# A change to a kernel

A Trainium2 kernel in raw Bass. Each change is traced through the code before it is run; then its result is given, and at the end why.

## The inputs

The reference program's inputs, by name, type and shape:

~~~text
L0_attn_x: float32 [1, 1024, 256]
L0_attn_w_qkv: float32 [256, 768]
L0_attn_w_g: float32 [256, 256]
L0_attn_w_proj: float32 [256, 256]
L0_attn_gn_weight: float32 [256]
L0_attn_gn_bias: float32 [256]
L0_ffn_gate_w: float32 [256, 768]
L0_ffn_up_w: float32 [256, 768]
L0_ffn_down_w: float32 [768, 256]
L0_ffn_gate_scale: float32 [768]
L0_ffn_up_scale: float32 [768]
L0_ffn_down_scale: float32 [256]
~~~

## The kernel

This version passes the check below. Parts that the changes do not touch are left out, as marked.

~~~python
from contextlib import ExitStack
import numpy as np
import concourse.bass as bass
from concourse import mybir
F32, F32R, F16, U32 = mybir.dt.float32, mybir.dt.float32r, mybir.dt.float16, mybir.dt.uint32
ALU = mybir.AluOpType
ACT = mybir.ActivationFunctionType
AX = mybir.AxisListType
P = 128
T, C, I = 1024, 256, 768
H, D = 16, 16
NT = T // P
KC = C // P
NI = I // P
TH = 4
GT = TH * P
NG = NT // TH
HG = 4
EPS = 1e-5
EXP_BITS, HALF_BIT = 0x7F800000, 0x00400000
LIFT = 2.0 ** 20
GRID_MIN = 1.5 * 2.0 ** -6
W_SCALE = 1.125 * 2.0 ** 119
H_SCALE = 2.0 ** -90
F_SCALE = 2.0 ** -60
GRID_SLOTS = 3
X_ROOTS = 3
NORM_ON_ACT = [0, 1, 2, 3, 4, 5, 6, 7]
CUTS = [0, 128, 384, 768]
PIECES = [(m, a, b) for a, b in zip(CUTS, CUTS[1:]) for m in ("gate", "up")] + [("down", 0, 3), ("down", 3, 6)]
SUB_ON_POOL = [0, 1, 2, 4, 5, 6, 7]
def subs(n):
    on_pool = sum(q < n for q in SUB_ON_POOL)
    return n - on_pool, on_pool
PRODUCTS = ([(g, i) for g in range(NG) for i in range(3)] + [(g, i) for g in range(NG) for i in range(3, NI)]
            + [(g, i) for g in range(NG, 2 * NG) for i in range(NI)])
PIECES_NEEDED = [2, 4, 4, 6, 6, 6]
REST_ON_POOL = [3, 4, 9, 10]
FUSE_SLOTS = 4
SG_SLOTS = 4
WARM_UP = 3
def rests(n):
    on_pool = sum(j < n for j in REST_ON_POOL)
    return n - on_pool, on_pool
def norms(n):
    on_act = sum(t < n for t in NORM_ON_ACT)
    return n - on_act, on_act
def products_until(g, i):
    return PRODUCTS.index((g, i)) + 1
# ... lines 50 to 63 left out
def masks():
    p = np.arange(P)
    return np.concatenate([
        np.eye(P), p[:, None] <= p[None, :], p[:, None] // D == p[None, :] // D,
        (p[:, None] // D) % 2 == np.arange(2)[None, :],
    ], 1).astype(np.float32)
def macaron(nc, x, w_qkv, w_g, w_proj, gn_w, gn_b, gate_w, up_w, down_w, gate_s, up_s, down_s,
            rotation_t, mask_t, out):
    with ExitStack() as ctx:
        def sb(name, shape, dt=F32):
            return ctx.enter_context(nc.sbuf_tensor(name, shape, dt))
        def sem(name):
            return ctx.enter_context(nc.semaphore(name))
# ... lines 77 to 106 left out
        rot = sb("rot", [P, 2, 2 * C])
# ... lines 108 to 128 left out
        early = 2 * KC * I // (2 * C)
        ident, causal, own = msk[:, 0:P], msk[:, P:2 * P], msk[:, 2 * P:3 * P]
        gate_col, up_col = vec[:, 0:NI], vec[:, NI:2 * NI]
        gnw_col, gnb_col = vec[:, 2 * NI:2 * NI + KC], vec[:, 2 * NI + KC:2 * NI + 2 * KC]
        v_own = [v2[:, b].rearrange("p (a e) w -> p a (e w)", e=2).rearrange("p a (u w) -> p a u w", w=D)[:, :, 0::3]
                 for b in range(2)]
        def piece(base, q):
            m, a, b = PIECES[q]
            if m == "down":
                return base[:, a * C:b * C].rearrange("p (k n) -> p k n", k=b - a)
            return base.rearrange("p (k n) -> p k n", k=KC)[:, :, a:b]
        def packed(ring, q):
            m, a, b = PIECES[q]
            k, n = (b - a, C) if m == "down" else (KC, b - a)
            return ring[:, q % GRID_SLOTS, 0:k * n].rearrange("p (k n) -> p k n", k=k)
        bank = [ctx.enter_context(nc.psum_tensor(f"bank{i}", [P, 512], F32)) for i in range(8)]
        turn = [(bank[0], bank[1])] * 2 + [(bank[1], bank[2]), (bank[5], bank[6])]
        pairs = [[(bank[2], bank[3]), (bank[4], bank[5])], [(bank[1], bank[2]), (bank[3], bank[4])]]
        downs = [bank[6], bank[7]] * TH + [bank[i] for i in (7, 0, 7, 0, 7, 0, 5, 6)]
        b_y, b_kv, b_qk, b_vg = bank[0][:, 0:C], bank[0][:, C:2 * C], bank[1], bank[2]
        b_sc = bank[3:7]
        b_qkT, b_turn = b_sc[0], b_sc[1]
        b_turned_y = [bank[7]] * (NT - 1) + [bank[5]]
        b_gn = [bank[7]] * (NT - 2) + [bank[6], bank[0]]
        x_in = [sem(f"x_in{n}") for n in range(3)]
        ident_in, mask_in, rows_in, ds_in = sem("ident_in"), sem("mask_in"), sem("rows_in"), sem("ds_in")
        raw_in = [sem(f"raw_in{q}") for q in range(len(PIECES))]
        wqkv_in, wg_in, wp_in, early_in, late_in, stored = (
            sem(n) for n in ("wqkv_in", "wg_in", "wp_in", "early_in", "late_in", "stored"))
        exp_done, clip_done, added, sub_dve, sub_pool, w_ready = (
            sem(n) for n in ("exp_done", "clip_done", "added", "sub_dve", "sub_pool", "w_ready"))
        shift_done, h_act, minus_done, high_taken = (sem(n) for n in ("shift_done", "h_act", "minus_done", "high_taken"))
        vec_turned, vec_done, ds_done, const_done, v_zero = (
            sem(n) for n in ("vec_turned", "vec_done", "ds_done", "const_done", "v_zero"))
        stats_done, aggr_done, ve_done, rstd_done, h_done, turned = (
            sem(n) for n in ("stats_done", "aggr_done", "ve_done", "rstd_done", "h_done", "turned"))
        hhi_done, hlo_done, gate_done, up_done, silu_done, fuse_done, fhi_done, flo_dve = (
            sem(n) for n in ("hhi_done", "hlo_done", "gate_done", "up_done", "silu_done", "fuse_done",
                             "fhi_done", "flo_dve"))
        flo_pool = sem("flo_pool")
        down_done, yd_done, x1_done, out_done = (sem(n) for n in ("down_done", "yd_done", "x1_done", "out_done"))
        h2_done, qk_done, rc_done, rs_done, rot_done, vg_done, v_done, sg_done = (
            sem(n) for n in ("h2_done", "qk_done", "rc_done", "rs_done", "rot_done", "vg_done", "v_done", "sg_done"))
        qk_turned, qk_copied, qT_copied = (sem(n) for n in ("qk_turned", "qk_copied", "qT_copied"))
        sc_done, sc_masked, y_done, kv_done, kvm_done, state_done = (
            sem(n) for n in ("sc_done", "sc_masked", "y_done", "kv_done", "kvm_done", "state_done"))
        yT_done, y_turned, wsum_done, wv_done, gd_done, gsq_done, gvar_done, gve_done, grstd_done, gn_done = (
            sem(n) for n in ("yT_done", "y_turned", "wsum_done", "wv_done", "gd_done", "gsq_done", "gvar_done", "gve_done",
                             "grstd_done", "gn_done"))
        gn_turned, ga_done, go_done, proj_done, x2_done = (
# ... lines 179 to 182 left out
        def roots_until(n):
            return next(i for i, (a, b) in enumerate(root_groups) if a <= n < b) + 1
# ... lines 185 to 191 left out
            def load_piece(q):
                m, a, b = PIECES[q]
                src = w_dram[m][:, a:b, :] if m == "down" else w_dram[m][:, :, a:b]
                sp.dma_start(piece(raws[m], q), src).then_inc(raw_in[q], 16)
# ... lines 196 to 221 left out
        def _(pool):
            def subtract(q):
                pool.wait_ge(added, q + 1)
                pool.tensor_tensor(packed(grid, q), piece(raws[PIECES[q][0]], q), packed(grid, q),
                                   ALU.subtract).then_inc(sub_pool, 1)
            def roots(i):
                a, b = root_groups[i]
                pool.wait_ge(aggr_done, b)
                pool.tensor_scalar(ve[:, a:b], mv[:, a:b, 1], EPS, None, ALU.add).then_inc(ve_done, 1)
                pool.wait_ge(ve_done, i + 1)
                pool.tensor_tensor(rstd[:, a:b], ve[:, a:b], neg_half[:, 0:b - a], ALU.pow).then_inc(rstd_done, 1)
            def rest_f(j):
                pool.wait_ge(fhi_done, j + 1)
                g, i = PRODUCTS[j]
                pool.tensor_tensor(flo[:, g % NG, i, :], fuse[:, j % FUSE_SLOTS, :], fhi[:, g % NG, i, :].bitcast(F32),
                                   ALU.subtract).then_inc(flo_pool, 1)
            def add_down(t):
                pool.wait_ge(yd_done, t + 1)
                pool.tensor_tensor(x1[:, t, :], yd[:, t % 2, :], xt[:, t, :], ALU.add).then_inc(x1_done, 1)
            def group_roots(c):
                pool.wait_ge(gvar_done, c + 1)
                if c >= 1:
                    pool.wait_ge(grstd_done, c)
                pool.tensor_scalar(gve[:, :], gvar[:, :], 1.0 / D, EPS, ALU.mult, ALU.add).then_inc(gve_done, 1)
                pool.wait_ge(gve_done, c + 1)
                if c >= 2:
                    pool.wait_ge(gn_done, c - 1)
                pool.tensor_tensor(grstd[:, c % 2], gve[:, :], neg_half[:, :], ALU.pow).then_inc(grstd_done, 1)
            def add_state(c):
                pool.wait_ge(kvm_done, c + 1)
                if c >= 2:
                    pool.wait_ge(state_done, c - 1)
                    pool.wait_ge(gn_done, c - 1)
                pool.wait_ge(y_done, c)
                pool.tensor_tensor(state[:, (c + 1) % 2], state[:, c % 2], kvm[:, :, :], ALU.add).then_inc(state_done, 1)
            pool.memset(neg_half[:, :], -0.5).then_inc(const_done, 1)
            pool.memset(v2[:, :, :, :], 0.0).then_inc(v_zero, 1)
            pool.wait_ge(const_done, 1)
            roots(0)
            roots(1)
            subtract(0)
            subtract(1)
            subtract(2)
            roots(2)
            subtract(4)
            subtract(5)
# ... lines 268 to 270 left out
            subtract(7)
            rest_f(9)
            add_down(0)
            add_down(1)
            roots(X_ROOTS)
            roots(X_ROOTS + 1)
            rest_f(10)
            add_down(2)
            add_down(3)
            roots(X_ROOTS + 2)
            roots(X_ROOTS + 3)
            add_down(4)
            add_down(5)
            add_down(6)
            add_down(7)
            add_state(1)
            roots(X_ROOTS + 4)
            for c in range(2, 5):
                group_roots(c - 2)
                add_state(c)
                roots(X_ROOTS + c + 3)
            group_roots(3)
            add_state(5)
            group_roots(4)
            roots(X_ROOTS + 8)
            roots(X_ROOTS + 9)
            add_state(6)
            group_roots(NT - 3)
            group_roots(NT - 2)
            group_roots(NT - 1)
            roots(X_ROOTS + NT + 2)
            roots(X_ROOTS + NT + 3)
        @block.scalar
        def _(act):
            def to_weights(q):
                if q in SUB_ON_POOL:
                    act.wait_ge(sub_pool, subs(q + 1)[1])
                else:
                    act.wait_ge(sub_dve, subs(q + 1)[0])
                nc.scalar.activation(piece(wr[PIECES[q][0]][:, :], q), packed(grid, q), ACT.Copy,
                                     scale=W_SCALE).then_inc(w_ready, 1)
            def norm_act(n):
                act.wait_ge(shift_done, roots_until(n))
                if n >= TH:
                    act.wait_ge(turned, n - TH + 1)
                nc.scalar.activation(h[:, n % TH, :], xt[:, n, :], ACT.Identity, scale=rstd[:, n:n + 1],
                                     bias=shift[:, n:n + 1]).then_inc(h_act, 1)
            def negative_ident():
                act.wait_ge(ident_in, 16)
                nc.scalar.activation(minus[:, :], ident, ACT.Copy, scale=-1.0 / H_SCALE).then_inc(minus_done, 1)
            def low_h(g, k):
                act.wait_ge(high_taken, KC * (g // NG) + k + 1)
                if g >= NG:
                    act.wait_ge(up_done, NG * NI)
                nc.scalar.activation(hlo[:, k, g % NG, :], turn[g][k][:, :], ACT.Copy, scale=H_SCALE).then_inc(hlo_done, 1)
            def turned_vectors():
                act.wait_ge(vec_turned, 1)
                nc.scalar.activation(vec[:, 0:NI], bank[7][:, 0:NI], ACT.Copy, scale=1.0 / (W_SCALE * H_SCALE))
                nc.scalar.activation(vec[:, NI:2 * NI], bank[7][:, NI:2 * NI], ACT.Copy,
                                     scale=F_SCALE / (W_SCALE * H_SCALE))
                nc.scalar.activation(vec[:, 2 * NI:], bank[7][:, 2 * NI:2 * NI + 2 * KC], ACT.Copy).then_inc(vec_done, 1)
            def half_scale():
                act.wait_ge(ds_in, 16)
                nc.scalar.activation(ds[:, :], ds[:, :], ACT.Copy, scale=0.5 / (W_SCALE * F_SCALE)).then_inc(ds_done, 1)
            def split_h(g, k):
                act.wait_ge(turned, (g if g < NG else g + NG) * TH + TH)
                if g >= NG:
                    act.wait_ge(up_done, NG * NI)
                nc.scalar.activation(hhi[:, k, g % NG, :], turn[g][k][:, :], ACT.Copy, scale=H_SCALE).then_inc(hhi_done, 1)
            def silu(j):
                if j == 0:
                    act.wait_ge(vec_done, 1)
                act.wait_ge(gate_done, j + 1)
                if j >= 2:
                    act.wait_ge(fuse_done, j - 1)
                i = PRODUCTS[j][1]
                nc.scalar.activation(gact[:, j % 2, :], pairs[j // (NG * NI)][j % 2][0][:, :], ACT.Silu,
                                     scale=gate_col[:, i:i + 1]).then_inc(silu_done, 1)
            def split_f(j):
                act.wait_ge(fuse_done, j + 1)
                if j >= NG * NI:
                    act.wait_ge(down_done, NT)
                g, i = PRODUCTS[j]
                nc.scalar.activation(fhi[:, g % NG, i, :], fuse[:, j % FUSE_SLOTS, :], ACT.Copy).then_inc(fhi_done, 1)
            def copy_h2(c):
                act.wait_ge(turned, NT + c + 1)
                if c >= 2:
                    act.wait_ge(qk_done, c - 1)
                    act.wait_ge(vg_done, c - 1)
                nc.scalar.activation(h2[:, c % 2, :, :], b_turn[:, 0:C].rearrange("p (k t) -> p k t", k=KC),
                                     ACT.Copy).then_inc(h2_done, 1)
            def copy_v(c):
                act.wait_ge(vg_done, c + 1)
                if c == 0:
                    act.wait_ge(v_zero, 1)
                if c >= 2:
                    act.wait_ge(kv_done, c - 1)
                    act.wait_ge(y_done, c - 1)
                nc.scalar.activation(v_own[c % 2], b_vg[:, 0:C].rearrange("p (a e w) -> p a e w", e=2, w=D),
                                     ACT.Copy).then_inc(v_done, 1)
                if c >= SG_SLOTS:
                    act.wait_ge(go_done, c - SG_SLOTS + 1)
                nc.scalar.activation(sg[:, c % SG_SLOTS, :, :], b_vg[:, C:2 * C].rearrange("p (k t) -> p k t", k=KC),
                                     ACT.Silu).then_inc(sg_done, 1)
            def copy_qk(c):
                act.wait_ge(qk_turned, c + 1)
                if c == 0:
                    act.wait_ge(mask_in, 16)
                if c >= 1:
                    act.wait_ge(sc_done, c)
                q_src, k_src = (b_qkT[:, a:a + C].rearrange("p (k t) -> p k t", k=KC) for a in (0, C))
                nc.scalar.activation(kT[:, :, :], k_src, ACT.Copy)
                for m in range(2):
                    last = nc.scalar.activation(qM[:, :, m, :], q_src, ACT.Copy, scale=msk[:, 3 * P + m:3 * P + m + 1])
                last.then_inc(qk_copied, 1)
                if c >= 2:
                    act.wait_ge(y_done, c - 1)
                nc.scalar.activation(qT[:, c % 2], q_src, ACT.Copy).then_inc(qT_copied, 1)
            def copy_y(c):
                act.wait_ge(y_done, c + 1)
                if c >= 2:
                    act.wait_ge(y_turned, c - 1)
                nc.scalar.activation(yT[:, c % 2, :, :], b_y.rearrange("p (k t) -> p k t", k=KC),
                                     ACT.Copy).then_inc(yT_done, 1)
            def take_y(c):
                act.wait_ge(y_turned, c + 1)
                if c >= 1:
                    act.wait_ge(gvar_done, c)
                nc.scalar.activation(gsq[:, :], b_turned_y[c][:, 0:C], ACT.Square).then_inc(gsq_done, 1)
                if c >= 2:
                    act.wait_ge(gn_done, c - 1)
                nc.scalar.activation(gd[:, c % 2], b_turned_y[c][:, 0:C], ACT.Copy).then_inc(gd_done, 1)
            def affine(c):
                act.wait_ge(gn_turned, c + 1)
                if c >= 1:
                    act.wait_ge(go_done, c)
                for k in range(KC):
                    last = nc.scalar.activation(ga[:, k, :], b_gn[c][:, C + k * P:C + (k + 1) * P], ACT.Identity,
                                                scale=gnw_col[:, k:k + 1], bias=gnb_col[:, k:k + 1])
                last.then_inc(ga_done, 1)
# ... lines 411 to 453 left out
            silu(8)
            split_f(6)
            silu(9)
            split_f(7)
            silu(10)
            split_f(8)
            to_weights(7)
            split_f(9)
            split_f(10)
            silu(11)
            split_f(11)
            copy_h2(0)
            copy_v(0)
            copy_h2(1)
            copy_qk(0)
            copy_h2(2)
            copy_qk(1)
            copy_v(1)
            copy_y(0)
            copy_h2(3)
            copy_qk(2)
            take_y(0)
            copy_y(1)
            copy_v(2)
            for c in range(2, 5):
                copy_h2(c + 2)
                copy_v(c + 1)
                affine(c - 2)
                copy_qk(c + 1)
                take_y(c - 1)
                copy_y(c)
            copy_h2(7)
            copy_v(6)
            affine(3)
            copy_qk(6)
            take_y(4)
            copy_y(5)
            copy_qk(7)
            affine(4)
            copy_v(7)
            copy_y(6)
            c, j0 = NT - 1, NG * NI
            take_y(c - 2)
            split_h(2, 0)
            split_h(2, 1)
            low_h(2, 0)
            low_h(2, 1)
            take_y(c - 1)
            copy_y(c)
            take_y(c)
            silu(j0)
            affine(c - 2)
            silu(j0 + 1)
            affine(c - 1)
            silu(j0 + 2)
# ... lines 509 to 533 left out
        def _(dve):
            def grid_step(q):
                dve.wait_ge(raw_in[q], 16)
                if q >= GRID_SLOTS:
                    dve.wait_ge(w_ready, q - GRID_SLOTS + 1)
                dve.tensor_scalar(packed(grid, q).bitcast(U32), piece(raws[PIECES[q][0]], q).bitcast(U32),
                                  EXP_BITS, HALF_BIT, ALU.bitwise_and, ALU.bitwise_or).then_inc(exp_done, 1)
            def grid_clip(q):
                dve.wait_ge(exp_done, q + 1)
                dve.tensor_scalar(packed(grid, q), packed(grid, q), GRID_MIN, LIFT, ALU.max, ALU.mult).then_inc(clip_done, 1)
            def grid_add(q):
                dve.wait_ge(clip_done, q + 1)
                w = piece(raws[PIECES[q][0]], q)
                dve.tensor_tensor(w, w, packed(grid, q), ALU.add).then_inc(added, 1)
            def subtract(q):
                dve.wait_ge(added, q + 1)
                dve.tensor_tensor(packed(grid, q), piece(raws[PIECES[q][0]], q), packed(grid, q),
                                  ALU.subtract).then_inc(sub_dve, 1)
            def shift_rows(g):
                a, b = root_groups[g]
                dve.wait_ge(rstd_done, g + 1)
                dve.scalar_tensor_tensor(out=shift[:, a:b], in0=mv[:, a:b, 0], scalar=-1.0, in1=rstd[:, a:b],
                                         op0=ALU.mult, op1=ALU.mult).then_inc(shift_done, 1)
            def tile_stats(n):
                if n < NT:
                    dve.wait_ge(x_in[min(n // 2, 2)], 16)
                elif n < 2 * NT:
                    dve.wait_ge(x1_done, n - NT + 1)
                else:
                    dve.wait_ge(x2_done, n - 2 * NT + 1)
                src = xt if n < NT else x1
                dve.bn_stats(stats[:, n, :], src[:, n % NT, :]).then_inc(stats_done, 1)
            def mean_var(n):
                dve.wait_ge(stats_done, n + 1)
                dve.bn_aggr(mv[:, n, :], stats[:, n, :]).then_inc(aggr_done, 1)
            def norm_stats(a, b):
                for n in range(a, b):
                    tile_stats(n)
                for n in range(a, b):
                    mean_var(n)
            def norm_tile(n):
                dve.wait_ge(rstd_done, roots_until(n))
                if n >= TH:
                    dve.wait_ge(turned, n - TH + 1)
                src = xt if n < NT else x1
                dve.tensor_scalar(h[:, n % TH, :], src[:, n % NT, :], mv[:, n, 0:1], rstd[:, n:n + 1],
                                  ALU.subtract, ALU.mult).then_inc(h_done, 1)
            def norm(a, b):
                for n in range(a, b):
                    norm_tile(n)
            def rest_h(g, k):
                dve.wait_ge(hhi_done, KC * g + k + 1)
                if g >= NG:
                    dve.wait_ge(up_done, NG * NI)
                dve.scalar_tensor_tensor(out=hlo[:, k, g % NG, :], in0=turn[g][k][:, :], scalar=H_SCALE,
                                         in1=hhi[:, k, g % NG, :].bitcast(F32), op0=ALU.mult,
                                         op1=ALU.subtract).then_inc(hlo_done, 1)
            def fuse_up(j):
                dve.wait_ge(up_done, j + 1)
# ... lines 593 to 602 left out
                dve.scalar_tensor_tensor(out=fuse[:, j % FUSE_SLOTS, :], in0=pairs[j // (NG * NI)][j % 2][1][:, :], scalar=up_col[:, i:i + 1],
                                         in1=gact[:, j % 2, :], op0=ALU.mult, op1=ALU.mult).then_inc(fuse_done, 1)
            def rest_f(j):
                dve.wait_ge(fhi_done, j + 1)
                if j >= NG * NI:
                    dve.wait_ge(down_done, NT)
                g, i = PRODUCTS[j]
                dve.tensor_tensor(flo[:, g % NG, i, :], fuse[:, j % FUSE_SLOTS, :], fhi[:, g % NG, i, :].bitcast(F32),
                                  ALU.subtract).then_inc(flo_dve, 1)
            def scale_down(d):
                dve.wait_ge(down_done, d + 1)
                if d == 0:
                    dve.wait_ge(ds_done, 1)
                if 2 <= d < NT + 2:
                    dve.wait_ge(x1_done, min(d - 1, NT))
                if d >= NT + 2:
                    dve.wait_ge(out_done, d - NT - 1)
                dve.tensor_tensor(yd[:, d % 2, :], downs[d][:, 0:C], ds[:, :], ALU.mult).then_inc(yd_done, 1)
            def add_down(d):
                dve.wait_ge(yd_done, d + 1)
                dve.tensor_tensor(xt[:, d - NT, :], yd[:, d % 2, :], x1[:, d - NT, :], ALU.add).then_inc(out_done, 1)
            def rotate_parts(c):
                dve.wait_ge(qk_done, c + 1)
                if c == 0:
                    dve.wait_ge(early_in, 16)
                if c == early:
                    dve.wait_ge(late_in, 16)
                if c >= 1:
                    dve.wait_ge(rot_done, 2 * c)
                src = b_qk[:, :].rearrange("p (i e) -> p i e", e=2)
                for a, dst, done in ((0, rc, rc_done), (C, rs, rs_done)):
                    dve.tensor_tensor(dst[:, :].rearrange("p (i e) -> p i e", e=2), src,
                                      rotation[:, c, a:a + C].unsqueeze(2).to_broadcast([P, C, 2]), ALU.mult).then_inc(done, 1)
            def rotate(c):
                dve.wait_ge(rc_done, c + 1)
                dve.wait_ge(rs_done, c + 1)
                if c >= 2:
                    dve.wait_ge(kv_done, c - 1)
                    dve.wait_ge(qk_turned, c - 1)
                rc2, rs2 = (t[:, :].rearrange("p (i e) -> p i e", e=2) for t in (rc, rs))
                ro = rot[:, c % 2, :].rearrange("p (i e) -> p i e", e=2)
                dve.tensor_tensor(ro[:, :, 0], rc2[:, :, 0], rs2[:, :, 1], ALU.subtract).then_inc(rot_done, 1)
                dve.tensor_tensor(ro[:, :, 1], rc2[:, :, 1], rs2[:, :, 0], ALU.add).then_inc(rot_done, 1)
            def mask_scores(c, r):
                dve.wait_ge(sc_done, c + 1)
                if c >= 1:
                    dve.wait_ge(y_done, c)
                dve.tensor_tensor(sc[:, r].rearrange("p k m t -> p (k m) t"),
                                  b_sc[r][:, :].rearrange("p (g t) -> p g t", t=P),
                                  causal.unsqueeze(1).to_broadcast([P, 2 * KC, P]), ALU.mult).then_inc(sc_masked, 1)
            def mask_kv(c):
                if c == 0:
                    dve.wait_ge(mask_in, 16)
                dve.wait_ge(kv_done, c + 1)
                if c >= 2:
                    dve.wait_ge(state_done, c - 1)
                dst = kvm[:, :, :] if c else state[:, 1]
                dve.tensor_tensor(dst, b_kv.rearrange("p (k d) -> p k d", k=KC),
                                  own.unsqueeze(1).to_broadcast([P, KC, P]), ALU.mult).then_inc(kvm_done, 1)
            def per_head(t):
                return t.rearrange("p (h d) -> p h d", h=H)
            def center_values():
                wv = wqkv[:, :, 2 * C:3 * C].rearrange("p k (h d) -> p k h d", h=H)
                dve.wait_ge(wqkv_in, 16)
                dve.tensor_reduce(wsum[:, :, :], wv, AX.X, ALU.add).then_inc(wsum_done, 1)
                dve.wait_ge(wsum_done, 1)
                for k in range(KC):
                    last = dve.scalar_tensor_tensor(out=wv[:, k], in0=wsum[:, k].unsqueeze(2).to_broadcast([P, H, D]),
                                                    scalar=-1.0 / D, in1=wv[:, k], op0=ALU.mult, op1=ALU.add)
                last.then_inc(wv_done, 1)
            def group_var(c):
                dve.wait_ge(gsq_done, c + 1)
                if c >= 1:
                    dve.wait_ge(gve_done, c)
                dve.tensor_reduce(gvar[:, :], per_head(gsq[:, :]), AX.X, ALU.add).then_inc(gvar_done, 1)
            def group_norm(c):
                dve.wait_ge(grstd_done, c + 1)
                dve.wait_ge(gd_done, c + 1)
                if c >= 1:
                    dve.wait_ge(gn_turned, c)
                dve.tensor_tensor(per_head(gn[:, :]), per_head(gd[:, c % 2]),
                                  grstd[:, c % 2].unsqueeze(2).to_broadcast([P, H, D]), ALU.mult).then_inc(gn_done, 1)
            def gated(c):
                dve.wait_ge(ga_done, c + 1)
                dve.wait_ge(sg_done, c + 1)
                if c >= 1:
                    dve.wait_ge(proj_done, c)
                dve.tensor_tensor(go[:, :, :], ga[:, :, :], sg[:, c % SG_SLOTS, :, :], ALU.mult).then_inc(go_done, 1)
            def add_proj(c):
                dve.wait_ge(proj_done, c + 1)
                dve.tensor_tensor(x1[:, c, :], b_gn[c][:, C:2 * C], x1[:, c, :], ALU.add).then_inc(x2_done, 1)
# ... lines 694 to 771 left out
            center_values()
            rotate_parts(0)
            scale_down(4)
            tile_stats(11)
            rotate(0)
            norm_tile(NT + 2)
            mean_var(11)
            norm_tile(11)
            scale_down(5)
            scale_down(6)
            rotate_parts(1)
            mask_scores(0, 0)
            mask_scores(0, 1)
            rotate(1)
            mask_scores(0, 2)
            mask_scores(0, 3)
            mask_kv(0)
            rotate_parts(2)
            rotate(2)
            mask_scores(1, 0)
            mask_scores(1, 1)
            scale_down(7)
            mask_scores(1, 2)
            mask_kv(1)
            mask_scores(1, 3)
            tile_stats(12)
            mean_var(12)
            norm_tile(12)
            for c in range(2, 5):
                group_var(c - 2)
                rotate_parts(c + 1)
                mask_scores(c, 0)
                mask_scores(c, 1)
                rotate(c + 1)
                if c >= 3:
                    add_proj(c - 3)
                group_norm(c - 2)
                mask_kv(c)
                mask_scores(c, 2)
                mask_scores(c, 3)
                norm_stats(NT + c + 3, NT + c + 4)
                gated(c - 2)
                norm_tile(NT + c + 3)
            rotate_parts(6)
            group_var(3)
            mask_scores(5, 0)
            mask_scores(5, 1)
            tile_stats(16)
            mask_kv(5)
            rotate(6)
            mask_scores(5, 2)
            add_proj(2)
            group_norm(3)
            mask_scores(5, 3)
            tile_stats(17)
            rotate_parts(7)
            mean_var(16)
            mean_var(17)
            tile_stats(18)
            gated(3)
            group_var(4)
            rotate(7)
            mask_scores(6, 0)
            mean_var(18)
            mask_scores(6, 1)
            mask_scores(6, 2)
            add_proj(3)
            mask_kv(6)
            group_norm(4)
            mask_scores(6, 3)
            tile_stats(19)
            norm_tile(16)
            mean_var(19)
            norm_tile(17)
            gated(4)
            norm_tile(18)
            norm_tile(19)
            c, j0 = NT - 1, NG * NI
            mask_scores(c, 0)
            group_var(c - 2)
            mask_scores(c, 1)
            mask_scores(c, 2)
            mask_scores(c, 3)
            group_var(c - 1)
            add_proj(c - 3)
            group_norm(c - 2)
            group_var(c)
            tile_stats(2 * NT + 4)
            group_norm(c - 1)
            mean_var(2 * NT + 4)
# ... lines 862 to 917 left out
            add_down(NT + 6)
            scale_down(NT + 7)
            add_down(NT + 7)
        @block.tensor
        def _(pe):
            def keep_busy(n):
                for _ in range(n):
                    pe.matmul(bank[6][:, 0:C], zeros[:, 0:P], zeros[:, 0:C], start=True, stop=True)
            def turn_h(g):
                n0 = (g if g < NG else g + NG) * TH
                if g == 1:
                    pe.wait_ge(hlo_done, KC)
                if g == 2:
                    pe.wait_ge(rs_done, NT)
                    pe.wait_ge(sg_done, NT)
                if g == 3:
                    pe.wait_ge(gd_done, NT)
                    pe.wait_ge(x2_done, NT - 1)
                for t in range(TH):
                    if g == 0 and t >= 2:
                        keep_busy(1)
                    if n0 + t in NORM_ON_ACT:
                        pe.wait_ge(h_act, norms(n0 + t + 1)[1])
                    else:
                        pe.wait_ge(h_done, norms(n0 + t + 1)[0])
                    for k in range(KC):
                        mm = pe.matmul(turn[g][k][:, t * P:(t + 1) * P], h[:, (n0 + t) % TH, k * P:(k + 1) * P], ident,
                                       is_transpose=True, start=(t == 0), stop=True, skip_group_check=True)
                    mm.then_inc(turned, 1)
            def take_high(g, k):
                pe.wait_ge(minus_done, 1)
                pe.wait_ge(hhi_done, KC * g + k + 1)
                pe.matmul(turn[g][k][:, :], minus[:, :], hhi[:, k, g % NG, :], start=False, stop=True,
                          skip_group_check=True).then_inc(high_taken, 1)
            def first_gate_up():
                for half in (hhi, hlo):
                    for k in range(KC):
                        if half is hhi:
                            take_high(0, k)
                        else:
                            pe.wait_ge(hlo_done, k + 1)
                        for m in ("gate", "up"):
                            if half is hhi and k == 0:
# ... lines 961 to 963 left out
                            if half is hlo and k == KC - 1:
                                mm.then_inc(gate_done if m == "gate" else up_done, 1)
            def gate_up(j, parts=("gate", "up")):
                g, i = PRODUCTS[j]
                if i == 0:
                    pe.wait_ge(hhi_done, KC * (g + 1))
                if j == NG * NI:
                    pe.wait_ge(hlo_done, KC * (NG + 1))
                elif j == NG * NI + 1:
                    pe.wait_ge(sc_masked, HG * NT)
                for m in parts:
                    if g < NG:
                        pe.wait_ge(w_ready, PIECES_NEEDED[i] - (m == "gate"))
                    if j >= 2:
                        pe.wait_ge(silu_done if m == "gate" else fuse_done, j - 1)
                    dst = pairs[g // NG][j % 2][m == "up"]
                    for half in (hhi, hlo):
                        if half is hlo:
                            pe.wait_ge(hlo_done, KC * (g + 1))
                        for k in range(KC):
                            mm = pe.matmul(dst[:, :], wr[m][:, k * I + i * P:k * I + (i + 1) * P], half[:, k, g % NG, :],
                                           start=(k == 0 and half is hhi), stop=(k == KC - 1 and half is hlo))
                    mm.then_inc(gate_done if m == "gate" else up_done, 1)
            def down(d, first=0, last=NI):
                g, t = divmod(d, TH)
                n = products_until(g, last - 1)
                pe.wait_ge(flo_dve, rests(n)[0])
                pe.wait_ge(flo_pool, rests(n)[1])
                if d == 0:
                    pe.wait_ge(w_ready, len(PIECES) - 1 if last <= NI // 2 else len(PIECES))
                if first == 0:
                    if d == 1:
                        pe.wait_ge(vec_done, 1)
                    elif 2 <= d < NT or NT + 2 <= d < NT + 6:
                        pe.wait_ge(yd_done, d - 1)
                    elif d == NT:
                        pe.wait_ge(gd_done, NT - 1)
                        pe.wait_ge(x2_done, NT - 2)
                    elif d == NT + 1:
                        pe.wait_ge(x2_done, NT)
                    elif d >= NT + 6:
                        pe.wait_ge(hlo_done, 2 * NG * KC)
                for i in range(first, last):
                    for half in (fhi, flo):
                        mm = pe.matmul(downs[d][:, 0:C], half[:, g % NG, i, t * P:(t + 1) * P],
                                       wr["down"][:, i * C:(i + 1) * C],
                                       start=(i == 0 and half is fhi), stop=(i == NI - 1 and half is flo))
                if last == NI:
                    mm.then_inc(down_done, 1)
            def turn_h2(c):
                pe.wait_ge(h_done, norms(NT + c + 1)[0])
                if c == 0:
                    pe.wait_ge(silu_done, NG * NI)
                elif c == 1:
                    pe.wait_ge(h2_done, 1)
                else:
                    pe.wait_ge(sc_masked, HG * (c - 2) + 2)
                for k in range(KC):
                    mm = pe.transpose(b_turn[:, k * P:(k + 1) * P], h[:, (NT + c) % TH, k * P:(k + 1) * P], ident)
                mm.then_inc(turned, 1)
            def project_qk(c):
                pe.wait_ge(h2_done, c + 1)
                if c == 0:
                    pe.wait_ge(wqkv_in, 16)
                    pe.wait_ge(hlo_done, KC * NG)
                else:
                    pe.wait_ge(rc_done, c)
                    pe.wait_ge(rs_done, c)
                for k in range(KC):
                    mm = pe.matmul(b_qk[:, :], h2[:, c % 2, k, :], wqkv[:, k, 0:2 * C], start=(k == 0), stop=(k == KC - 1))
                mm.then_inc(qk_done, 1)
            def project_vg(c):
                pe.wait_ge(h2_done, c + 1)
                if c == 0:
                    pe.wait_ge(wv_done, 1)
                    pe.wait_ge(wg_in, 16)
                    pe.wait_ge(silu_done, NG * NI)
                else:
                    pe.wait_ge(sg_done, c)
                for k in range(KC):
                    pe.matmul(b_vg[:, 0:C], h2[:, c % 2, k, :], wqkv[:, k, 2 * C:3 * C], start=(k == 0), stop=(k == KC - 1))
                for m in range(KC):
                    for k in range(KC):
                        mm = pe.matmul(b_vg[:, C + m * P:C + (m + 1) * P], wg[:, k, m * P:(m + 1) * P],
                                       h2[:, c % 2, k, :], start=(k == 0), stop=(k == KC - 1))
                mm.then_inc(vg_done, 1)
            def turn_qk(c):
                pe.wait_ge(rot_done, 2 * (c + 1))
                if c == 0:
                    pe.wait_ge(fuse_done, NG * NI)
                else:
                    pe.wait_ge(sc_masked, HG * (c - 1) + 1)
                for a in range(2 * KC):
                    mm = pe.transpose(b_qkT[:, a * P:(a + 1) * P], rot[:, c % 2, a * P:(a + 1) * P], ident)
                mm.then_inc(qk_turned, 1)
            def scores(c):
                pe.wait_ge(qk_copied, c + 1)
                pe.wait_ge(qT_copied, c + 1)
                pe.wait_ge(h2_done, min(c + 2, NT))
                if c == 0:
                    pe.wait_ge(fuse_done, NG * NI)
                    pe.wait_ge(yd_done, NT - 1)
                else:
                    pe.wait_ge(sc_masked, HG * c)
                for k in range(KC):
                    for r in range(HG):
                        at = slice(r * 2 * D, (r + 1) * 2 * D)
                        mm = pe.matmul(b_sc[r][:, k * C:(k + 1) * C], kT[at, k, :],
                                       qM[at, k].rearrange("p m t -> p (m t)"), start=True, stop=True)
                mm.then_inc(sc_done, 1)
            def values(c):
                pe.wait_ge(v_done, c + 1)
                if c < NT - 1:
                    pe.wait_ge(kvm_done, c + 1)
                if c >= 1:
                    pe.wait_ge(yT_done, c)
                    pe.wait_ge(qT_copied, c + 1)
                if c >= 2:
                    pe.wait_ge(state_done, c - 1)
                if c >= 1:
                    for k in range(KC):
                        pe.matmul(b_y[:, k * P:(k + 1) * P], state[:, c % 2, k, :], qT[:, c % 2, k, :], start=(k == 0), stop=False,
                                  skip_group_check=True)
                for k in range(KC):
                    for r in range(HG):
                        if k == 0:
                            pe.wait_ge(sc_masked, c * HG + r + 1)
                        for m in range(2):
                            hd = (k * HG + r) * 2 + m
                            mm = pe.matmul(b_y[r * 2 * D:(r + 1) * 2 * D, k * P:(k + 1) * P], v2[:, c % 2, hd, :],
                                           sc[:, r, k, m, :], start=(c == 0 and m == 0), stop=(m == 1), skip_group_check=True)
                mm.then_inc(y_done, 1)
            def update_state(c):
                pe.wait_ge(rot_done, 2 * (c + 1))
                pe.wait_ge(v_done, c + 1)
                if c == 0:
                    pe.wait_ge(hlo_done, KC * NG)
                else:
                    pe.wait_ge(yT_done, c)
                    pe.wait_ge(kvm_done, c)
                for k in range(KC):
                    mm = pe.matmul(b_kv[:, k * P:(k + 1) * P], rot[:, c % 2, C + k * P:C + (k + 1) * P],
                                   v_own[c % 2][:, 4 * k:4 * k + 4], start=True, stop=True)
                mm.then_inc(kv_done, 1)
            def turn_y(c):
                pe.wait_ge(yT_done, c + 1)
                if c == 0:
                    pe.wait_ge(yd_done, NT)
                elif c == NT - 1:
                    pe.wait_ge(sc_masked, HG * NT)
                elif c == NT - 2:
                    pe.wait_ge(gd_done, c)
                    pe.wait_ge(ga_done, c - 1)
                    pe.wait_ge(x2_done, c - 2)
                else:
                    pe.wait_ge(ga_done, c)
                    if c >= 2:
                        pe.wait_ge(x2_done, c - 1)
                for k in range(KC):
                    mm = pe.transpose(b_turned_y[c][:, k * P:(k + 1) * P], yT[:, c % 2, k, :], ident)
                mm.then_inc(y_turned, 1)
            def turn_gn(c):
                pe.wait_ge(gn_done, c + 1)
                if c == NT - 1:
                    pe.wait_ge(yT_done, NT)
                elif c == NT - 2:
                    pe.wait_ge(sc_masked, HG * NT)
                elif c >= 1:
                    pe.wait_ge(x2_done, c)
                pe.wait_ge(gd_done, NT - 1 if c >= NT - 3 else c + 1)
                for k in range(KC):
                    mm = pe.transpose(b_gn[c][:, C + k * P:C + (k + 1) * P], gn[:, k * P:(k + 1) * P], ident)
                mm.then_inc(gn_turned, 1)
            def project_out(c):
                pe.wait_ge(go_done, c + 1)
                if c == 0:
                    pe.wait_ge(wp_in, 16)
                pe.wait_ge(gd_done, NT - 1 if c >= NT - 4 else c + 2)
                pe.wait_ge(ga_done, c + 1)
                for k in range(KC):
                    mm = pe.matmul(b_gn[c][:, C:2 * C], go[:, k, :], wp[:, k, :], start=(k == 0), stop=(k == KC - 1))
                mm.then_inc(proj_done, 1)
            pe.wait_ge(v_zero, 1)
            zeros = v2[:, 0].rearrange("p h w -> p (h w)")
# ... lines 1148 to 1150 left out
            pe.wait_ge(rows_in, 16 * 4)
            pe.transpose(bank[7][:, 0:2 * NI + 2 * KC], rows[:, :], ident[0:2 * NI + 2 * KC, 0:2 * NI + 2 * KC]).then_inc(vec_turned, 1)
            turn_h(0)
            keep_busy(2)
# ... lines 1155 to 1183 left out
            down(3)
            turn_h2(0)
            down(4, 0, NI // 2)
            down(5, 0, NI // 2)
            turn_h2(1)
            project_qk(0)
            down(4, NI // 2)
            down(5, NI // 2)
            project_vg(0)
            turn_qk(0)
            down(6)
            project_qk(1)
            scores(0)
            project_vg(1)
            turn_h2(2)
            update_state(0)
            turn_qk(1)
            project_qk(2)
            values(0)
            scores(1)
            down(7)
            turn_qk(2)
            turn_h2(3)
            update_state(1)
            turn_y(0)
            project_vg(2)
            values(1)
            project_qk(3)
            scores(2)
            for c in range(2, 5):
                if c >= 3:
                    project_out(c - 3)
                project_vg(c + 1)
                turn_h2(c + 2)
                update_state(c)
                turn_qk(c + 1)
                turn_gn(c - 2)
                project_qk(c + 2)
                turn_y(c - 1)
                values(c)
                scores(c + 1)
            update_state(5)
            project_vg(6)
            turn_h2(7)
            project_out(2)
            project_qk(7)
            turn_gn(3)
            turn_qk(6)
            turn_y(4)
            values(5)
            scores(6)
            update_state(6)
            project_out(3)
            turn_qk(7)
            project_vg(7)
            turn_gn(4)
            values(6)
            turn_y(5)
            scores(7)
            c, j0 = NT - 1, NG * NI
            turn_h(2)
            turn_y(c - 1)
            take_high(2, 0)
            take_high(2, 1)
            values(c)
            project_out(c - 3)
            turn_y(c)
            gate_up(j0, ("gate",))
            turn_gn(c - 2)
            gate_up(j0, ("up",))
# ... lines 1254 to 1293 left out
_INS = ["L0_attn_x", "L0_attn_w_qkv", "L0_attn_w_g", "L0_attn_w_proj", "L0_attn_gn_weight", "L0_attn_gn_bias",
        "L0_ffn_gate_w", "L0_ffn_up_w", "L0_ffn_down_w", "L0_ffn_gate_scale", "L0_ffn_up_scale", "L0_ffn_down_scale"]
def kernel(**inputs):
# ... lines 1297 to 1302 left out
    for name, a in given.items():
        arrays[f"in_{name}"] = a
        args.append(nc.dram_tensor(f"in_{name}", a.shape, mybir.dt.from_np(a.dtype), kind="ExternalInput").ap())
    out = nc.dram_tensor("out", (1, T, C), F32, kind="ExternalOutput").ap()
# ... lines 1307 to 1310 left out
~~~

## The check

Each version is built for the chip and then run in the instruction-level simulator with its race detector on. The run must end, and the outputs must be finite and agree with the reference within bounds. A version can fail by a data race, a semaphore race, a deadlock, NaN or inf, wrong values, a read of memory that it has not written, or a refusal by the build. The simulator fills memory that was never written with NaN and refuses most reads of bytes that still belong to an earlier tile.

## Change 1, to the kernel above

~~~diff
--- before.py
+++ after.py
@@ -145,7 +145,8 @@
         turn = [(bank[0], bank[1])] * 2 + [(bank[1], bank[2]), (bank[5], bank[6])]
         pairs = [[(bank[2], bank[3]), (bank[4], bank[5])], [(bank[1], bank[2]), (bank[3], bank[4])]]
         downs = [bank[6], bank[7]] * TH + [bank[i] for i in (7, 0, 7, 0, 7, 0, 5, 6)]
-        b_y, b_kv, b_qk, b_vg = bank[0][:, 0:C], bank[0][:, C:2 * C], bank[1], bank[2]
+        b_y, b_qk, b_vg = bank[0][:, 0:C], bank[1], bank[2]
+        b_kv = bank[2][:, 0:KC * 2 * D]
         b_sc = bank[3:7]
         b_qkT, b_turn = b_sc[0], b_sc[1]
         b_turned_y = [bank[7]] * (NT - 1) + [bank[5]]
@@ -283,12 +284,12 @@
             add_down(5)
             add_down(6)
             add_down(7)
+            roots(X_ROOTS + 4)
             add_state(1)
-            roots(X_ROOTS + 4)
             for c in range(2, 5):
                 group_roots(c - 2)
+                roots(X_ROOTS + c + 3)
                 add_state(c)
-                roots(X_ROOTS + c + 3)
             group_roots(3)
             add_state(5)
             group_roots(4)
@@ -466,15 +467,15 @@
             copy_v(0)
             copy_h2(1)
             copy_qk(0)
+            copy_v(1)
             copy_h2(2)
             copy_qk(1)
-            copy_v(1)
             copy_y(0)
+            copy_v(2)
+            copy_qk(2)
             copy_h2(3)
-            copy_qk(2)
             take_y(0)
             copy_y(1)
-            copy_v(2)
             for c in range(2, 5):
                 copy_h2(c + 2)
                 copy_v(c + 1)
@@ -488,9 +489,9 @@
             copy_qk(6)
             take_y(4)
             copy_y(5)
+            copy_v(7)
             copy_qk(7)
             affine(4)
-            copy_v(7)
             copy_y(6)
             c, j0 = NT - 1, NG * NI
             take_y(c - 2)
@@ -657,8 +658,10 @@
                 if c >= 2:
                     dve.wait_ge(state_done, c - 1)
                 dst = kvm[:, :, :] if c else state[:, 1]
-                dve.tensor_tensor(dst, b_kv.rearrange("p (k d) -> p k d", k=KC),
-                                  own.unsqueeze(1).to_broadcast([P, KC, P]), ALU.mult).then_inc(kvm_done, 1)
+                dve.tensor_tensor(dst.rearrange("p k (r w) -> p k r w", r=HG),
+                                  b_kv.rearrange("p (k w) -> p k w", k=KC).unsqueeze(2).to_broadcast([P, KC, HG, 2 * D]),
+                                  own.rearrange("p (r w) -> p r w", r=HG).unsqueeze(1).to_broadcast([P, KC, HG, 2 * D]),
+                                  ALU.mult).then_inc(kvm_done, 1)
             def per_head(t):
                 return t.rearrange("p (h d) -> p h d", h=H)
             def center_values():
@@ -785,17 +788,17 @@
             rotate(1)
             mask_scores(0, 2)
             mask_scores(0, 3)
+            rotate_parts(2)
             mask_kv(0)
-            rotate_parts(2)
             rotate(2)
             mask_scores(1, 0)
             mask_scores(1, 1)
             scale_down(7)
             mask_scores(1, 2)
-            mask_kv(1)
             mask_scores(1, 3)
             tile_stats(12)
             mean_var(12)
+            mask_kv(1)
             norm_tile(12)
             for c in range(2, 5):
                 group_var(c - 2)
@@ -806,18 +809,17 @@
                 if c >= 3:
                     add_proj(c - 3)
                 group_norm(c - 2)
-                mask_kv(c)
                 mask_scores(c, 2)
                 mask_scores(c, 3)
                 norm_stats(NT + c + 3, NT + c + 4)
                 gated(c - 2)
+                mask_kv(c)
                 norm_tile(NT + c + 3)
             rotate_parts(6)
             group_var(3)
             mask_scores(5, 0)
             mask_scores(5, 1)
             tile_stats(16)
-            mask_kv(5)
             rotate(6)
             mask_scores(5, 2)
             add_proj(2)
@@ -826,6 +828,7 @@
             tile_stats(17)
             rotate_parts(7)
             mean_var(16)
+            mask_kv(5)
             mean_var(17)
             tile_stats(18)
             gated(3)
@@ -836,13 +839,13 @@
             mask_scores(6, 1)
             mask_scores(6, 2)
             add_proj(3)
-            mask_kv(6)
             group_norm(4)
             mask_scores(6, 3)
             tile_stats(19)
             norm_tile(16)
             mean_var(19)
             norm_tile(17)
+            mask_kv(6)
             gated(4)
             norm_tile(18)
             norm_tile(19)
@@ -1040,6 +1043,8 @@
                     pe.wait_ge(silu_done, NG * NI)
                 else:
                     pe.wait_ge(sg_done, c)
+                if c >= 2:
+                    pe.wait_ge(kvm_done, c - 1)
                 for k in range(KC):
                     pe.matmul(b_vg[:, 0:C], h2[:, c % 2, k, :], wqkv[:, k, 2 * C:3 * C], start=(k == 0), stop=(k == KC - 1))
                 for m in range(KC):
@@ -1073,17 +1078,18 @@
                 mm.then_inc(sc_done, 1)
             def values(c):
                 pe.wait_ge(v_done, c + 1)
-                if c < NT - 1:
-                    pe.wait_ge(kvm_done, c + 1)
                 if c >= 1:
                     pe.wait_ge(yT_done, c)
                     pe.wait_ge(qT_copied, c + 1)
+                    pe.wait_ge(kvm_done, 1)
                 if c >= 2:
                     pe.wait_ge(state_done, c - 1)
                 if c >= 1:
                     for k in range(KC):
                         pe.matmul(b_y[:, k * P:(k + 1) * P], state[:, c % 2, k, :], qT[:, c % 2, k, :], start=(k == 0), stop=False,
                                   skip_group_check=True)
+                if c < NT - 1:
+                    update_state(c)
                 for k in range(KC):
                     for r in range(HG):
                         if k == 0:
@@ -1095,15 +1101,13 @@
                 mm.then_inc(y_done, 1)
             def update_state(c):
                 pe.wait_ge(rot_done, 2 * (c + 1))
-                pe.wait_ge(v_done, c + 1)
-                if c == 0:
-                    pe.wait_ge(hlo_done, KC * NG)
-                else:
-                    pe.wait_ge(yT_done, c)
-                    pe.wait_ge(kvm_done, c)
+                pe.wait_ge(sg_done, c + 2)
                 for k in range(KC):
-                    mm = pe.matmul(b_kv[:, k * P:(k + 1) * P], rot[:, c % 2, C + k * P:C + (k + 1) * P],
-                                   v_own[c % 2][:, 4 * k:4 * k + 4], start=True, stop=True)
+                    for r in range(HG):
+                        a = k * HG + r
+                        mm = pe.matmul(b_kv[r * 2 * D:(r + 1) * 2 * D, k * 2 * D:(k + 1) * 2 * D],
+                                       rot[:, c % 2, C + a * 2 * D:C + (a + 1) * 2 * D], v_own[c % 2][:, a],
+                                       start=True, stop=True)
                 mm.then_inc(kv_done, 1)
             def turn_y(c):
                 pe.wait_ge(yT_done, c + 1)
@@ -1196,17 +1200,15 @@
             scores(0)
             project_vg(1)
             turn_h2(2)
-            update_state(0)
             turn_qk(1)
             project_qk(2)
             values(0)
             scores(1)
+            project_vg(2)
             down(7)
             turn_qk(2)
             turn_h2(3)
-            update_state(1)
             turn_y(0)
-            project_vg(2)
             values(1)
             project_qk(3)
             scores(2)
@@ -1215,14 +1217,12 @@
                     project_out(c - 3)
                 project_vg(c + 1)
                 turn_h2(c + 2)
-                update_state(c)
                 turn_qk(c + 1)
                 turn_gn(c - 2)
                 project_qk(c + 2)
                 turn_y(c - 1)
                 values(c)
                 scores(c + 1)
-            update_state(5)
             project_vg(6)
             turn_h2(7)
             project_out(2)
@@ -1232,10 +1232,9 @@
             turn_y(4)
             values(5)
             scores(6)
-            update_state(6)
+            project_vg(7)
             project_out(3)
             turn_qk(7)
-            project_vg(7)
             turn_gn(4)
             values(6)
             turn_y(5)
~~~

### Trace

Step 1. Hunks, in order.
- `b_kv` leaves bank[0] columns 256:512 for `bank[2][:, 0:KC*2*D]`, columns 0:64, inside `b_vg`.
- Pool: `roots(X_ROOTS + 4)` and the loop's `roots` move ahead of `add_state`.
- ACT: `copy_v(1)`, `copy_v(2)` and `copy_v(7)` move earlier; `copy_qk(2)` moves ahead of `copy_h2(3)`.
- `mask_kv`: 4-D views, `b_kv` broadcast over HG.
- DVE: `mask_kv(0)`, (1), loop (c), (5) and (6) move later.
- `project_vg`: for c >= 2, waits `kvm_done` c-1.
- `values`: the `kvm_done` c+1 wait goes; `kvm_done` 1 is added for c >= 1; `update_state(c)` is called inside for c < 7.
- `update_state`: drops v_done, hlo_done, yT_done and kvm_done waits, adds `sg_done` c+2, and makes 8 matmuls of 32 columns.
- PE schedule: separate `update_state` calls go; `project_vg(2)` and `project_vg(7)` move earlier.

Step 2. Shapes. `rot[:, c % 2, C + a*32:C + (a+1)*32]` is a [128, 32] stationary operand, so output is 32 partitions at 32r, a legal column tile. `v_own[c%2][:, a]` selects two heads by 16, 32 columns, with a = k*4+r from 0 to 7. Destination columns are k*32:(k+1)*32. The old product used `v_own[:, 4k:4k+4]`, 128 columns. Only own-head blocks survived the mask; these lie inside the 32-wide diagonal block for each r. Partition 32r+x now holds columns for heads 2a and 2a+1.

Step 3. Does the broadcast put them right? `dst` is viewed [P, 2, 4, 32], and the source repeats each 32-wide block over r'. `own` at [p, r', w] is 1 only where p//16 == (r'*32+w)//16, so r' = p//32. The wrong-r' repeats become zero times a finite value. All 128 partitions of the 64 columns are written by r = 0..3, so no unwritten word is read. DVE has one PSUM input here; the second is SBUF. Each matmul has start=True; a cleared bit does not change finished neighbours' data. Values hold.

Step 4. Is bank 2 free when `update_state(c)` writes? It waits `sg_done` c+2. `copy_v(c+1)` ends with the sg activation, which follows its v read on ACT, and ScalarE is FIFO. For c = 0: `project_vg(1)` precedes `values(0)` on PE, and sg_done 2 means both reads of bank 2 for tile 1 are over. For c = 3: sg_done 5. For c = 6: sg_done 8, and `project_vg(7)` now stands before `values(6)`. The same wait implies v_done c+1. Closed by `pe.wait_ge(sg_done, c + 2)`.

Step 5. Who waits before overwriting kv? `project_vg(2)` waits kvm_done 1, so `mask_kv(0)` has read; `project_vg(5)` waits 4, covering kv(3); `project_vg(7)` waits 6, covering kv(5). kv(6) has no later `project_vg`. Its next overwriter must be found in step 8.

Step 6. Does the new order deadlock? `values(0)` needs sg_done 2: `copy_v(1)` follows `copy_qk(0)`, which needs `turn_qk(0)`, issued earlier. `project_vg(2)` needs `mask_kv(0)`, behind `rotate_parts(2)`, which needs qk_done 3 from `project_qk(2)`, issued before `values(0)`. `values(1)` needs sg_done 3: `copy_v(2)` follows `copy_y(0)`, whose y_done 1 comes from `values(0)`, and vg_done 3 is issued already. `copy_qk(2)` needs `turn_qk(2)`, ahead of `values(1)`.
Middle trip c = 2: `project_vg(3)` needs kvm_done 2; `mask_kv(1)` needs kv_done 2 from `values(1)`. `mask_kv(2)` sits behind `gated(0)`, whose ga_done 1 follows `copy_v(3)` and `turn_gn(0)`, both supplied before `values(2)`. Last: `values(5)` needs sg_done 7, and `copy_v(6)` follows `copy_h2(7)`, supplied by `turn_h2(7)` after sc_masked 22. `mask_kv(5)` needs kv_done 6; PE before it wants gn_done 4 and x2_done 3, both earlier on DVE. `values(6)` needs sc_masked 28 and sg_done 8, neither behind `mask_kv(6)`. No cycle appears.

Step 7. State data. `values(1)` reads state[:, 1] after `kvm_done` 1, the first mask's destination. `values(c)` for c >= 2 waits state_done c-1, produced by `add_state(c-1)`. kvm is reused under `state_done` c-1. `add_state(c)` waits y_done c before rewriting its slot. These close. Removing the old bank 0 waits is harmless in bank 0, as kv is no longer there; `values` still waits yT_done c for `b_y`.

Step 8. The next writer of bank 2 after kv(6). `turn[2]` is `(bank[1], bank[2])`. PE issues `values(6)`, `turn_y(5)`, `scores(7)`, `turn_h(2)`. In `turn_h(2)`, n0 = (2+2)*4 = 16, and t = 0, k = 1 transposes into `bank[2][:, 0:128]`, covering kv columns 0:64. Its waits are `rs_done` 8, `sg_done` 8 and `h_done` norms(17)[0] = 17-8 = 9.
h_done 9 is `norm_tile(16)`. DVE order is now `norm_tile(16)`, `mean_var(19)`, `norm_tile(17)`, `mask_kv(6)`, `gated(4)`. So h_done 9 (and 10 for t = 1) is reached before `mask_kv(6)` is even issued. `mask_kv(6)` reads bank 2 columns 0:64 on all partitions.

Step 9. Could an earlier PE wait imply kvm_done 7? `scores(7)` waits qk_copied 8, qT_copied 8, h2_done 8, sc_masked 28; `mask_scores(6, 3)` precedes `mask_kv(6)`. Its ACT inputs are `copy_qk(7)`, needing sc_done 7, y_done 6 and turn_qk(7). `turn_y(5)` waits yT_done 6, ga_done 5, x2_done 4. `affine(4)` needs go_done 4, that is `gated(3)`, earlier. `values(6)` waits state_done 5, hence kvm_done 6 only. Does the rstd for tile 16 pass through `add_state(6)`? `roots(X_ROOTS + 8)` and `+ 9` precede it on Pool. `root_groups` is not printed, but the next roots follow `group_roots(5)`, which needs a `group_var(5)` issued after `norm_tile(19)`, so tile 16 must use the earlier ones. Nothing supplies the order.

Step 10. Could the old code hide this? There `mask_kv(6)` read bank[0], so `turn_h(2)` on bank 2 needed only sg_done. The move created a reader for which `turn_h` got no wait. PE then writes bank 2 while DVE reads it or is about to, in the same quadrants; the Trainium skill's PSUM page calls this a collision between engines, needing a semaphore guard by bank and quadrant. The kernel supplies none.

Step 11. Ranking. Deadlock and semaphore counts close; shapes and mask arithmetic close. The unordered pair, transposes of `turn_h(2)` against `mask_kv(6)` on bank 2, remains on every schedule as a missing edge. Wrong state values would only follow from it. The forecast is a data race at that pair.

Verdict before the run: it fails with a data race (chance of passing: 4 in 100).

### Result

The version failed with a data race.

~~~text
PsumBankConflict: PSUM bank conflict (core 0): PE WRITE(bank2) and the earlier DVE READ(bank2) both use PSUM bank 2, partitions 0-31, and nothing orders them: the earlier instruction is DVE instruction #196 and engine PE is only synchronized with DVE instructions through #193.
Prior Instruction I-1192 : DVE TensorTensor wait:S[state_done]>=5 out=[dt.float32@kvm_set:[[256, 128], [1, 256]]] in=[dt.float32@bank2_set:[[512, 128], [32, 2], [0, 4], [1, 32]], dt.float32@msk_set+256:[[386, 128], [0, 2], [1, 128]]] op=AluOpType.mult  update:S[kvm_done]++1
Current Instruction I-2371 :  PE Matmult out=[dt.float32@bank2_set:[[512, 128], [1, 128]]] in=[dt.float32@msk_set:[[386, 128], [1, 128]], dt.float32@h_set+128:[[1024, 128], [1, 128]]] start_tensor_calc=True stop_tensor_calc=True is_transpose=True tile_size=(128, 128) tile_position=(0, 0)  update:S[turned]++1
~~~

## Trying a fix

Step 8 found this fault. The message's DVE read, I-1192 with `state_done` >= 5, is `mask_kv(6)`; I-2371 is the first k = 1 transpose of `turn_h(2)`. PE knows DVE through #193, the read is #196: `turn_h(2)` lacks a wait for `kvm_done` 7, that is NT - 1.

~~~diff
--- before.py
+++ after.py
@@ -934,4 +934,5 @@
                     pe.wait_ge(rs_done, NT)
                     pe.wait_ge(sg_done, NT)
+                    pe.wait_ge(kvm_done, NT - 1)
                 if g == 3:
                     pe.wait_ge(gd_done, NT)
~~~

`mask_kv` runs for c = 0 to 6, so `kvm_done` ends at 7 and the wait covers the last read of bank 2. The risk is deadlock: `mask_kv(6)` needs `kv_done` 7 from `values(6)`, and `norm_tile(17)` ahead of it needs `turned` 14, where 16 are supplied before `turn_h(2)`. `mean_var(19)` needs `project_out(3)`, also earlier. No cycle appears. A later fault in left-out lines remains possible but unlikely. Chance of passing: 88 in 100.

The patched version passed the check.

The run confirms that the added wait orders the reported pair without a deadlock in the simulator; the patched version was not run on a chip. The patch cures the fault and keeps the whole change. It orders slightly more than it must: the bank 1 transposes of `turn_h(2)` now also wait for `mask_kv(6)`, though only those into bank 2 need it. No second place to mend shows in the printed lines.

## Why change 1 failed

The deciding rule, from the checker and the Trainium skill's PSUM page, is that accesses of two engines to one bank and quadrant need an ordering semaphore. Before the change, `b_kv` lay in bank 0, and `values(6)` waited for `kvm_done` 7 ahead of `turn_h(2)`; the change removed both protections.

On a chip. The PSUM page says that an overlap raises `PSUM_COLLISION` and mostly gives the reader wrong data. The late read could also find the transposes of h in place of kv. Neither was run on a chip.

The trace in hindsight. The forecast was right, and by the real cause. Step 8 decided it, and step 9 rightly rules out an indirect order; it leans on the left-out `root_groups`, but argues from printed order around it. Step 10 names the move between banks but passes over the `kvm_done` wait that `values` lost. The patched version only adds a wait and passed, so the simulator met no other fault in the change.

To carry over. When a PSUM region moves to another bank, list every later access to the new bank by another engine, including the next phase's, and check that waits, direct or through other engines, order it after the last read of the moved data. If that read also moves later on its engine, recount which instruction the existing semaphore value really reaches.
